# A change to a kernel

A Trainium2 kernel in raw Bass. Each change is traced through the code before it is run; then its result is given, and at the end why.

## The inputs

From the reference program:

~~~python
kernel_name = 'mk_macaron_d1_jaxref_r4_aebc8a'
_drawn_inputs = setup_inputs
def setup_inputs(seed: int=0):
    np.random.seed(seed)
    _w = jnp.asarray
    def _L0_attn_setup():
        import jax, jax.numpy as jnp
        import numpy as np
        NUM_HEADS = 16
        LN_EPS = 1e-05
        FEAT_EPS = 0.0001
        key = jax.random.key(seed)
        ks = jax.random.split(key, 4)
        B, L, D = (2, 512, 256)
        scale = 0.02
        return {'x': jax.random.normal(ks[0], (B, L, D), dtype=jnp.float32), 'Wqkv': jax.random.normal(ks[1], (3 * D, D), dtype=jnp.float32) * scale, 'bqkv': jnp.zeros((3 * D,), dtype=jnp.float32), 'Wout': jax.random.normal(ks[2], (D, D), dtype=jnp.float32) * scale, 'bout': jnp.zeros((D,), dtype=jnp.float32), 'gamma': jnp.ones((D,), dtype=jnp.float32), 'beta': jnp.zeros((D,), dtype=jnp.float32)}
    _L0_attn_in = _L0_attn_setup()
    def _L0_ffn_setup():
        import jax, jax.numpy as jnp
        import numpy as np
        BLOCK = 16
        _GRID = jnp.array([0.0, 0.5, 1.0, 1.5, 2.0, 3.0, 4.0, 6.0], dtype=jnp.float32)
        _MID = jnp.array([0.25, 0.75, 1.25, 1.75, 2.5, 3.5, 5.0], dtype=jnp.float32)
        def fp4_quant_dequant(x):
            shape = x.shape
            xb = x.reshape(shape[:-1] + (shape[-1] // BLOCK, BLOCK))
            scale = jnp.max(jnp.abs(xb), axis=-1, keepdims=True) / 6.0
            scale = jnp.maximum(scale, jnp.float32(1e-12))
            xn = xb / scale
            idx = jnp.searchsorted(_MID, jnp.abs(xn))
            q = _GRID[idx] * jnp.sign(xn) * scale
            return q.reshape(shape)
        def fp4_linear(x, w):
            xq = fp4_quant_dequant(x)
            wq = fp4_quant_dequant(w)
            return jnp.einsum('bsk,nk->bsn', xq, wq)
        key = jax.random.key(seed)
        k1, k2, k3, k4 = jax.random.split(key, 4)
        H, I = (256, 704)
        x = jax.random.normal(k1, (4, 1024, H), dtype=jnp.float32)
        w_gate = jax.random.normal(k2, (I, H), dtype=jnp.float32) * 0.02
        w_up = jax.random.normal(k3, (I, H), dtype=jnp.float32) * 0.02
        w_down = jax.random.normal(k4, (H, I), dtype=jnp.float32) * 0.02
        return {'x': x, 'w_gate': w_gate, 'w_up': w_up, 'w_down': w_down}
    _L0_ffn_in = _L0_ffn_setup()
    _d = {'L0_attn_x': _L0_attn_in['x'], 'L0_attn_Wqkv': _L0_attn_in['Wqkv'], 'L0_attn_bqkv': _L0_attn_in['bqkv'], 'L0_attn_Wout': _L0_attn_in['Wout'], 'L0_attn_bout': _L0_attn_in['bout'], 'L0_attn_gamma': _L0_attn_in['gamma'], 'L0_attn_beta': _L0_attn_in['beta'], 'L0_ffn_w_gate': _L0_ffn_in['w_gate'], 'L0_ffn_w_up': _L0_ffn_in['w_up'], 'L0_ffn_w_down': _L0_ffn_in['w_down']}
    _x0 = _d['L0_attn_x']
    _d['L0_attn_x'] = jax.random.normal(jax.random.fold_in(jax.random.key(seed), 1), (16, 1024, 256), dtype=_x0.dtype)
    del _x0
    return _d
def setup_inputs(seed=0):
    import zlib
    import numpy as np
    out = dict(_drawn_inputs(seed))
    spreads = {'L0_attn_bqkv': (0.0, 0.1),
     'L0_attn_bout': (0.0, 0.1),
     'L0_attn_gamma': (1.0, 0.2),
     'L0_attn_beta': (0.0, 0.1)}
    factors = {'L0_ffn_w_gate': 3.281, 'L0_ffn_w_up': 3.259, 'L0_ffn_w_down': 3.286}
    for name, (base, spread) in spreads.items():
        noise = np.random.default_rng([zlib.crc32(name.encode()), seed]).standard_normal(out[name].shape)
        drawn = base * np.exp(spread * noise) if base else spread * noise
        out[name] = jnp.asarray(drawn.astype(out[name].dtype))
    for name, factor in factors.items():
        out[name] = (out[name] * factor).astype(out[name].dtype)
    return out
~~~

## The kernel

This version passes the check below. Parts that the changes do not touch are left out, as marked.

~~~python
from contextlib import ExitStack
import concourse.bass as bass
from concourse import mybir
F32 = mybir.dt.float32
F16 = mybir.dt.float16
BF16 = mybir.dt.bfloat16
I16 = mybir.dt.int16
I32 = mybir.dt.int32
ALU = mybir.AluOpType
ACT = mybir.ActivationFunctionType
AXX = mybir.AxisListType.X
RMAX = bass.bass_isa.ReduceOp.max
P = 128
D = 256
DC = D // P
INNER = 704
# ... lines 17 to 21 left out
HEADS, E = 16, 16
# ... lines 23 to 37 left out
def over_block(ap, n):
    return ap.unsqueeze(2).to_broadcast([ap.shape[0], n, BLK])
def high_half(ap):
    return ap.bitcast(I16).rearrange("p (n two) -> p n two", two=2)[:, :, 1]
def column(ap, t):
    return ap[:, bass.ds(t, 1)]
def valid(t, n):
    return not isinstance(t, int) or 0 <= t < n
TURN = 8
ATTN_TURN = 4
def pipeline(eng, step, n, ahead, behind, turn=TURN):
    first, end = behind, n - ahead
    end -= (end - first) % turn
    for i in range(-ahead, first):
        step(i, i % 2)
    with eng.Fori(first, end - turn + 1, turn) as i:
        for k in range(turn):
            step(i + k, (first + k) % 2)
    for i in range(end, n + behind):
        step(i, i % 2)
def macaron(nc, x, wqkv, bqkv, wout, bout, gamma, beta, wg, wu, wd, out):
    B, L, _ = x.shape
    N = B * L // P
# ... lines 61 to 63 left out
    with ExitStack() as whole:
        def sem(name):
            return whole.enter_context(nc.semaphore(name))
        def sbuf(name, shape, dt=F32, scope=whole):
            return scope.enter_context(nc.sbuf_tensor(name, shape, dt))
# ... lines 69 to 80 left out
        prepare_ffn(nc, sem, sbuf, x_sb, wg, wu, wd, wgu_hi, wgu_lo, wd_hi, wd_lo, unscale, ident, ident16, minus_half, eps, minus_one, offsets)
        x_loaded, stored = sem("x_loaded"), sem("stored")
        attn_added = sem("attn_added")
        ffn_sems = {n: sem("ffn_" + n) for n in FFN_SEMS}
        for half in range(2):
            if half == 1:
                attention(nc, sem, sbuf, N, CH, x_sb, wqkv, bqkv, wout, bout, gamma, beta, ident, ident16,
                          minus_half, minus_one, eps, ffn_sems["added"], attn_added)
            ffn(nc, ffn_sems, sbuf, N, half, x_sb, x_t, out_t, wgu_hi, wgu_lo, wd_hi, wd_lo, unscale,
                minus_half, eps, minus_one, offsets, x_loaded, attn_added, stored)
def prepare_ffn(nc, sem, sbuf, x_sb, wg, wu, wd, wgu_hi, wgu_lo, wd_hi, wd_lo, unscale, ident, ident16, minus_half, eps, minus_one, offsets):
    NG = WT * XB
    ND = DC * HB
    with ExitStack() as scope:
        def sb(name, shape, dt=F32):
            return sbuf(name, shape, dt, scope)
# ... lines 97 to 118 left out
        ps = scope.enter_context(nc.psum_tensor("ps_prep", [P, 4, 1024], F16))
        loaded = [sem(f"w_loaded_{n}") for n in names]
        zeroed, ident_done = sem("prep_zeroed"), sem("ident_done")
        step, top_ready, gtop_ready = sem("prep_step"), sem("prep_top"), sem("prep_gtop")
        split_ready, t_done, t_copied = sem("prep_split"), sem("prep_transposed"), sem("prep_copied")
        val_ready, hi_ready = sem("prep_val"), sem("prep_hi")
# ... lines 125 to 193 left out
        def _(pe):
            pe.wait_ge(ident_done, 4)
            for s, (w, width, src, _) in enumerate(sets):
# ... lines 197 to 199 left out
                for j, a in enumerate(src):
                    last = nc.tensor.transpose(ps[:, s % 4, j * width:(j + 1) * width], a, ident16[:width, :width])
                last.then_inc(t_done, 1)
        @block.scalar
        def _(act):
            for w in range(3):
                act.wait_ge(val_ready, w + 1)
                if w < 2:
                    last = nc.scalar.activation(hi[w], value(w), ACT.Copy)
                else:
                    for a in (0, INNER):
                        last = nc.scalar.activation(hi[2][:, :, a:a + INNER], value(w), ACT.Copy)
                last.then_inc(hi_ready, 1)
# ... lines 213 to 215 left out
def round_to_fp4(nc, then, y, word, expo, magic, summed, q):
# ... lines 217 to 219 left out
    then(nc.vector.tensor_tensor(summed, word, magic, ALU.add))
# ... lines 221 to 224 left out
X_AHEAD = 4
W = INNER + D
def ffn(nc, S, sbuf, N, half, x_sb, x_t, out_t, wgu_hi, wgu_lo, wd_hi, wd_lo, unscale, minus_half, eps, minus_one, offsets,
        x_loaded, attn_added, stored):
    base, round_base = half * N, half * (N + X_AHEAD)
    AHEAD, BEHIND = 6, 6
    with ExitStack() as scope:
        def sb(name, shape, dt=F32):
            return sbuf(f"ffn{half}_{name}", shape, dt, scope)
        def pair(name, shape, dt=F32):
            return [sb(f"{name}{j}", shape, dt) for j in range(2)]
        def psum(name, shape, dt=F32):
            return scope.enter_context(nc.psum_tensor(f"ffn{half}_{name}", shape, dt))
# ... lines 238 to 261 left out
        def ready(eng, name, t, k=1, per=1):
            eng.wait_ge(S[name], (t + base) * per + k)
        def freed(eng, name, t, bufs, per=1):
            before = t + base - bufs + 1
            if not (isinstance(before, int) and before <= 0):
                eng.wait_ge(S[name], before * per)
        def turned(eng, name, t, par):
            eng.wait_ge(S[name + ("_even", "_odd")[par]], (t + base - par) * 8 + 16)
        def turned_before(eng, name, t, par):
            if not (isinstance(t + base, int) and t + base < 2):
# ... lines 272 to 274 left out
        def round_freed(eng, name, r, bufs):
            before = r + X_AHEAD + round_base - bufs + 1
            if not (isinstance(before, int) and before <= 0):
                eng.wait_ge(S[name], before)
# ... lines 279 to 285 left out
        def _(sp):
            def load(t):
                if not (isinstance(t, int) and t == 0):
# ... lines 289 to 291 left out
            def step(i, par):
                tx, th, tl, to = i + 2, i - 2, i + 14, i - 6
                even_odd = ("_even", "_odd")[par]
                if half == 0 and valid(tl, N):
# ... lines 296 to 308 left out
                if half == 1 and valid(to, N):
                    ready(sp, "added", to)
                    sp.sem_inc(S["turn"], 1)
                    sp.dma_start(out_t[to], x_sb[:, to, :]).then_inc(stored, 16)
            pipeline(sp, step, N, 14, BEHIND)
            if half == 1:
                sp.wait_ge(stored, 16 * N)
        @block.vector
        def _(dve):
            def step(i, par):
# ... lines 319 to 345 left out
                if valid(ta, N):
                    ready(dve, "down_done", ta)
                    ready(dve, "h_unscale", ta)
                    nc.vector.scalar_tensor_tensor(x_sb[:, ta, :], ps_down[:, 0:D], column(h_unscale, ta), x_sb[:, ta, :], ALU.mult, ALU.add).then_inc(S["added"], 1)
                if back:
# ... lines 351 to 355 left out
                    nc.vector.tensor_scalar(q[oth][:, back].bitcast(I16), odd[:, back].bitcast(I16), TO_CODE, TO_CODE, ALU.add, ALU.subtract).then_inc(S["q"], 1)
# ... lines 357 to 370 left out
                if valid(th, N):
                    ready(dve, "h_pow2", th)
                    nc.vector.tensor_scalar(h_rpow2[par][:].bitcast(I32), h_pow2[par][:].bitcast(I32), -1.0, RPOW2_BITS, ALU.mult, ALU.add).then_inc(S["h_rpow2"], 1)
            pipeline(dve, step, N, AHEAD, BEHIND)
        @block.gpsimd
        def _(pool):
            def step(i, par):
                th, tx, ts = i - 2, i + 2, i + 5
                oth = 1 - par
                if valid(ts, N):
                    ready(pool, "var", ts)
                    freed(pool, "xn", ts, 2)
                    nc.gpsimd.tensor_tensor(rstd[oth][:], var[oth][:], eps[:], ALU.add).then_inc(S["var_eps"], 1)
# ... lines 384 to 404 left out
        def _(act):
            def step(i, par):
                oth = 1 - par
                tg, ts, tm, tn = i, i - 1, i + 6, i + 5
# ... lines 409 to 417 left out
                if valid(tm, N):
                    if half == 0:
                        act.wait_ge(x_loaded, (tm + 1) * 16)
                    else:
                        act.wait_ge(attn_added, tm + 1)
                    freed(act, "shift", tm, 2)
                    nc.scalar.activation(scaled_x[:], x_sb[:, tm, :], ACT.Copy, scale=-1.0 / (16.0 * D), accum_out=neg_mean[par][:]).then_inc(S["neg_mean"], 1)
                if valid(tm, N):
                    ready(act, "neg_mean", tm)
                    freed(act, "var_eps", tm, 2)
                if valid(ts, N):
# ... lines 429 to 431 left out
                    nc.scalar.activation(column(h_unscale, ts), h_pow2[oth][:], ACT.Copy, scale=unscale[:, 2:3]).then_inc(S["h_unscale"], 1)
                if valid(tm, N):
                    nc.scalar.activation(squares[par][:], x_sb[:, tm, :], ACT.Square, bias=neg_mean[par][:], scale=1.0 / 16.0, accum_out=var[par][:]).then_inc(S["var"], 1)
# ... lines 435 to 445 left out
        def _(pe):
            def step(i, par):
                tg, td = i, i - 4
                if valid(tg, N):
# ... lines 450 to 453 left out
                    for s, (a, b) in enumerate(GU_SLICES):
                        for n, (c, w, k) in enumerate(terms):
                            last = nc.tensor.matmul(ps_gu[par][:, a:b], xT[par][:, c, :], w[:, k, a:b], start=(n == 0), stop=(n == len(terms) - 1))
                        if s == 1:
                            last.then_inc(S["gate_done"], 1)
                    last.then_inc(S["up_done"], 1)
                if valid(td, N):
# ... lines 461 to 463 left out
                    for n, (c, w) in enumerate(terms):
                        last = nc.tensor.matmul(ps_down[:, 0:D], hT[par][:, c, :], w[:, c, :], start=(n == 0), stop=(n == len(terms) - 1))
                    last.then_inc(S["down_done"], 1)
            pipeline(pe, step, N, AHEAD, BEHIND)
ATTN_SEMS = ("sums", "stats", "var", "rstd", "shift", "xn", "x_hi", "x_split", "turn", "xT_even", "xT_odd", "qk_done", "relu", "exp", "feat", "k_even", "k_odd",
             "q_feat", "q_rows", "v_done", "v_nat", "v_eo_even", "v_eo_odd", "kT_done", "k_nat", "scores_done", "masked", "kv_done", "kv_first", "kv_second",
             "mid", "before", "num_done", "den", "rden", "o_ready", "o_hi", "o_split", "oT_even", "oT_odd", "proj_done",
             "z_sums", "z_stats", "z_var", "z_rstd", "z_gamma", "x_beta")
SUB = P // 2
PAIRS = P // (2 * E)
VW = E + 1
def attention(nc, sem, sbuf, N, CH, x_sb, wqkv, bqkv, wout, bout, gamma, beta, ident, ident16, minus_half, minus_one, eps, ffn_added, attn_added):
    with ExitStack() as scope:
        def sb(name, shape, dt=F32, into=scope):
            return sbuf("attn_" + name, shape, dt, into)
        def pair(name, shape, dt=F32):
            return [sb(f"{name}{j}", shape, dt) for j in range(2)]
        def psum(name, shape, dt=F32, into=scope):
            return into.enter_context(nc.psum_tensor("attn_" + name, shape, dt))
        S = {n: sem("attn_" + n) for n in ATTN_SEMS}
        wqkv_hi = sb("wqkv_hi", [P, DC, 3 * D], F16)
        wqkv_lo = sb("wqkv_lo", [P, DC, 3 * D], F16)
        unscale = sb("unscale", [P, 2])
# ... lines 487 to 493 stand in the diff
        causal = sb("causal", [P, SUB])
        diag = sb("diag", [P, DC, 2 * PAIRS])
        even = sb("even", [P, 1])
        odd = sb("odd", [P, 1])
# ... lines 498 to 505 stand in the diff
                          v_bias, rows, causal, diag, even, odd, of_pair, of_pair_eps, z_eps, ones3, bout3, feat_eps, keep)
        AHEAD, BEHIND = 4, 4
        bn6 = sb("bn6", [P, 6])
        mv = pair("mv", [P, 2])
        rstd = pair("rstd", [P, 1])
        shift = pair("shift", [P, 1])
        xn = sb("xn", [P, D])
        x_hl = pair("x_hl", [P, 2 * D], F16)
        xT = pair("xT", [P, 2 * DC, P], F16)
        expo = pair("expo", [P, 2 * DC, P])
        q_feat = pair("q_feat", [P, DC, P])
        q_rows = pair("q_rows", [P, DC, 2, P])
        k_eo = pair("k_eo", [P, DC, 2, 2, SUB])
        k_nat = sb("k_nat", [P, D])
        v_nat = pair("v_nat", [P, 2, HEADS // 2, VW])
        v_eo = pair("v_eo", [P, 2, 2, HEADS // 2, VW])
        scores = sb("scores", [P, 2, DC, 2, 2, SUB])
        first, second = sb("first", [P, HEADS, VW]), sb("second", [P, HEADS, VW])
        mid = pair("mid", [P, HEADS, VW])
        before = pair("before", [P, HEADS, VW])
        den, rden = sb("den", [P, HEADS]), sb("rden", [P, HEADS])
        o = sb("o", [P, D])
# ... lines 528 to 536 left out
        ps_sc = psum("ps_sc", [P, 2, DC, 2, 2, SUB])
        ps_num = psum("ps_num", [P, HEADS, VW])
        ps_kv = psum("ps_kv", [P, 2, 512])
        set_up = sem("attn_set_up")
        SET_UP = 5
        block = scope.enter_context(nc.Block())
        def ready(eng, name, t, k=1, per=1):
            eng.wait_ge(S[name], t * per + k)
        def freed(eng, name, t, bufs, per=1):
            before = t - bufs + 1
            if not (isinstance(before, int) and before <= 0):
                eng.wait_ge(S[name], before * per)
        def half(s):
            return slice(s * SUB, (s + 1) * SUB)
        ps_kT, ps_v = ps_kT_v[:, 0:D], ps_kT_v[:, D:2 * D]
        def half_state(s):
            return ps_kv[:, s, 0:HEADS * VW].rearrange("p (h w) -> p h w", w=VW)
        def own_head():
            return diag[:].rearrange("p c h -> p (c h)").unsqueeze(2).to_broadcast([P, HEADS, VW])
# ... lines 556 to 559 left out
        def turned_before(eng, name, t, par):
            if not (isinstance(t, int) and t < 2):
                turned(eng, name, t - 2, par)
        @block.sync
        def _(sp):
            def step(i, par):
                tx, tv, to, oth = i + 2, i + 1, i - 1, 1 - par
                even_odd = ("_even", "_odd")[oth]
                if valid(tx, N):
                    ready(sp, "x_split", tx)
                    sp.sem_inc(S["turn"], 1)
                    freed(sp, "v_done", tx, 2)
                    sp.sem_inc(S["turn"], 1)
                    sp.dma_start_transpose(xT[par][:], x_hl[par][:]).then_inc(S["xT" + ("_even", "_odd")[par]], 16)
                if valid(tv, N):
                    ready(sp, "v_nat", tv)
                    sp.sem_inc(S["turn"], 1)
                    freed(sp, "num_done", tv, 2)
                    sp.sem_inc(S["turn"], 1)
                    for s in range(2):
                        for a in range(2):
                            sp.dma_start(v_eo[oth][half(a), s, a], v_nat[oth][half(s), a]).then_inc(S["v_eo" + even_odd], 16)
                if valid(to, N):
                    ready(sp, "o_split", to)
                    sp.sem_inc(S["turn"], 1)
                    freed(sp, "proj_done", to, 2)
                    sp.sem_inc(S["turn"], 1)
                    sp.dma_start_transpose(oT[oth][:], o_hl[oth][:]).then_inc(S["oT" + even_odd], 16)
            sp.wait_ge(set_up, SET_UP)
            pipeline(sp, step, N, AHEAD, BEHIND, ATTN_TURN)
        @block.vector
        def _(dve):
# ... lines 592 to 601 stand in the diff
                    freed(dve, "z_rstd", tz, 2)
                    nc.vector.bn_stats(z_bn6[:], ps_z[:, 0:D]).then_inc(S["z_sums"], 1)
                if valid(ts, N):
                    dve.wait_ge(ffn_added, ts + 1)
                    freed(dve, "stats", ts, 1)
                    freed(dve, "shift", ts, 2)
                    nc.vector.bn_stats(bn6[:], x_sb[:, ts, :]).then_inc(S["sums"], 1)
                if valid(tz, N):
                    ready(dve, "z_sums", tz)
                if valid(ta, N):
                    ready(dve, "x_beta", ta)
                    ready(dve, "z_rstd", ta)
                    ready(dve, "z_gamma", ta)
                    nc.vector.scalar_tensor_tensor(x_sb[:, ta, :], zg[:], z_rstd[par][:], x_sb[:, ta, :], ALU.mult, ALU.add).then_inc(attn_added, 1)
                if valid(tz, N):
                    nc.vector.bn_aggr(z_mv[oth][:], z_bn6[:]).then_inc(S["z_stats"], 1)
                if valid(ts, N):
                    ready(dve, "sums", ts)
                if valid(tf, N):
                    ready(dve, "v_done", tf)
                    freed(dve, "kv_done", tf, 2)
                    if not (isinstance(tf, int) and tf < 2):
                        placed(dve, tf - 2, oth)
                    nc.vector.scalar_tensor_tensor(v_nat[oth][:].rearrange("p a j w -> p (a j) w")[:, :, 0:E], blocks(ps_v), unscale[:, 0:1], blocks(v_bias[:]),
                                                   ALU.mult, ALU.add).then_inc(S["v_nat"], 1)
                if valid(ts, N):
                    nc.vector.bn_aggr(mv[par][:], bn6[:]).then_inc(S["stats"], 1)
# ... lines 629 to 640 stand in the diff
                if valid(tm, N):
                    ready(dve, "num_done", tm)
                    nc.vector.tensor_scalar(den[:], ps_num[:, :, E], 4.0 * FEAT_EPS, None, ALU.add).then_inc(S["den"], 1)
                    ready(dve, "den", tm)
                    nc.vector.reciprocal(rden[:], den[:]).then_inc(S["rden"], 1)
                    ready(dve, "rden", tm)
# ... lines 647 to 657 stand in the diff
        def _(pool):
            nc.gpsimd.memset(before[0][:], 0.0).then_inc(set_up, 1)
            for j in range(2):
                nc.gpsimd.memset(v_nat[j][:], 1.0).then_inc(set_up, 1)
                nc.gpsimd.memset(v_eo[j][:], 0.0).then_inc(set_up, 1)
            pool.wait_ge(set_up, SET_UP)
            def step(i, par):
                oth = 1 - par
                tn, tl, tb, to, tz = i + 3, i + 2, i - 2, i - 1, i - 3
                if valid(i, N):
                    ready(pool, "feat", i)
                    freed(pool, "scores_done", i, 2)
                if valid(tn, N):
# ... lines 671 to 676 stand in the diff
                    nc.gpsimd.tensor_scalar(k_eo[par][:, :, :, 1, :], k, FEAT_EPS, odd[:], ALU.add, ALU.mult).then_inc(S["k_odd"], 1)
                if valid(tn, N):
                    ready(pool, "var", tn)
                    nc.gpsimd.tensor_tensor(rstd[oth][:], rstd[oth][:], minus_half[:], ALU.pow).then_inc(S["rstd"], 1)
                if valid(tn, N):
                    ready(pool, "rstd", tn)
                if valid(tl, N):
                    ready(pool, "x_hi", tl)
                    nc.gpsimd.tensor_tensor(x_hl[par][:, D:], xn[:], x_hl[par][:, 0:D], ALU.subtract).then_inc(S["x_split"], 1)
                if valid(tn, N):
# ... lines 687 to 698 stand in the diff
                        pool.wait_ge(attn_added, tz - 1)
                    nc.gpsimd.tensor_tensor(z_rstd[oth][:], z_mv[oth][:, 1:2], z_eps[:], ALU.add).then_inc(S["z_var"], 1)
                    ready(pool, "z_var", tz)
                    nc.gpsimd.tensor_tensor(z_rstd[oth][:], z_rstd[oth][:], minus_half[:], ALU.pow).then_inc(S["z_rstd"], 1)
                if valid(to, N):
                    ready(pool, "o_hi", to)
                    nc.gpsimd.tensor_tensor(o_hl[oth][:, D:], o[:], o_hl[oth][:, 0:D], ALU.subtract).then_inc(S["o_split"], 1)
            pipeline(pool, step, N, AHEAD, BEHIND, ATTN_TURN)
        @block.scalar
        def _(act):
            def step(i, par):
                oth = 1 - par
                tn, tf, to = i + 3, i + 1, i - 1
                if valid(i, N):
                    ready(act, "kT_done", i)
                    freed(act, "kv_done", i, 1)
                    nc.scalar.activation(k_nat[:], ps_kT, ACT.Identity, bias=feat_eps[:]).then_inc(S["k_nat"], 1)
                if valid(i, N):
                    ready(act, "feat", i)
                    freed(act, "num_done", i, 2)
                    nc.scalar.activation(q_feat[par][:], expo[par][:, 0:DC, :], ACT.Identity, bias=feat_eps[:]).then_inc(S["q_feat"], 1)
                    for j in range(2):
                        last = nc.scalar.activation(q_rows[par][:, :, j, :], expo[par][:, 0:DC, :], ACT.Identity, bias=of_pair_eps[:, j:j + 1], scale=of_pair[:, j:j + 1])
                    last.then_inc(S["q_rows"], 1)
# ... lines 723 to 737 left out
                if valid(to, N):
                    ready(act, "o_ready", to)
                    turned_before(act, "oT", to, oth)
# ... lines 741 to 745 left out
        def _(pe):
            def step(i, par):
                oth = 1 - par
                tf, tn, to = i + 1, i - 1, i - 2
                if valid(i, N):
                    ready(pe, "feat", i)
                    ready(pe, "v_nat", i)
                    for c in range(DC):
                        last = nc.tensor.transpose(ps_kT[:, c * P:(c + 1) * P], expo[par][:, DC + c, :], ident[:])
                    last.then_inc(S["kT_done"], 1)
                if valid(tf, N):
                    turned(pe, "xT", tf, oth)
                    freed(pe, "feat", tf, 1)
                    terms = three_terms(xT[oth], wqkv_hi, wqkv_lo)
                    for col in range(2 * DC):
                        at = slice(col * P, (col + 1) * P)
                        nc.tensor.matmul(ps_qk[:, col, :], bqk3[:, at], ones3[:], start=True, stop=False)
                        for n, (aT, w) in enumerate(terms):
                            last = nc.tensor.matmul(ps_qk[:, col, :], w[:, at], aT, start=False, stop=(n == len(terms) - 1))
                    last.then_inc(S["qk_done"], 1)
                if valid(tf, N):
                    if valid(i, N):
                        ready(pe, "k_nat", i)
# ... lines 769 to 786 stand in the diff
                        pe.wait_ge(S["before"], tn)
                    ready(pe, "q_feat", tn)
                    placed(pe, tn, oth)
                    ready(pe, "masked", tn)
                    freed(pe, "o_ready", tn, 1)
                    for c in range(DC):
                        for s, st in enumerate((before, mid)):
                            nc.tensor.matmul(ps_num[half(s), c * 2 * PAIRS:(c + 1) * 2 * PAIRS, :], q_feat[oth][:, c, half(s)], st[oth][:, c * 2 * PAIRS:(c + 1) * 2 * PAIRS, :],
                                             start=True, stop=False, skip_group_check=True)
                        for j in range(PAIRS):
                            h = 2 * (c * PAIRS + j)
                            for s in range(2):
                                last = nc.tensor.matmul(ps_num[half(s), h:h + 2, :], scores[:, j // 2, c, s, j % 2, :], v_eo[oth][:, s, :, c * PAIRS + j, :],
                                                        start=False, stop=(j == PAIRS - 1), skip_group_check=True)
                    last.then_inc(S["num_done"], 1)
                if valid(i, N):
                    ready(pe, "k_odd", i)
                    ready(pe, "q_rows", i)
                    freed(pe, "masked", i, 1)
                    for c in range(DC):
                        for s in range(2):
# ... lines 808 to 813 stand in the diff
                    nc.tensor.matmul(ps_z[:, 0:D], ones3[:], bout3[:], start=True, stop=False)
                    terms = three_terms(oT[par], wout_hi, wout_lo)
                    for n, (aT, w) in enumerate(terms):
                        last = nc.tensor.matmul(ps_z[:, 0:D], aT, w, start=False, stop=(n == len(terms) - 1))
                    last.then_inc(S["proj_done"], 1)
            pe.wait_ge(set_up, SET_UP)
            pipeline(pe, step, N, AHEAD, BEHIND, ATTN_TURN)
def prepare_attention(nc, sem, sbuf, N, CH, wqkv, bqkv, wout, bout, gamma, beta, ident, ident16, wqkv_hi, wqkv_lo, unscale, wout_hi, wout_lo, o_scale, bqk3, one,
                      v_bias, rows, causal, diag, even, odd, of_pair, of_pair_eps, z_eps, ones3, bout3, feat_eps, keep):
    QT = 3 * DC
    with ExitStack() as scope:
        raw = sbuf("raw_qkvo", [P, QT + DC, D], F32, scope)
        raw_qkv, raw_out = raw[:, 0:QT, :], raw[:, QT:, :]
        hi = sbuf("qkvo_hi", [P, QT + DC, D], F16, scope)
        lo = sbuf("qkvo_lo", [P, QT + DC, D], F16, scope)
        top, gtop, pow2, up2 = [sbuf("qkvo_" + n, [P, 2], F32, scope) for n in ("top", "gtop", "pow2", "up2")]
        v_top, o_up, o_down = [sbuf("qkvo_" + n, [P, 1], F32, scope) for n in ("v_top", "o_up", "o_down")]
        bqk_rows = sbuf("bqk_rows", [3, 2 * D], F32, scope)
        spare3 = sbuf("spare3", [3, 2, 2 * D], F32, scope)
        part3 = sbuf("part3", [3, 2, 2 * D], BF16, scope)
        z_up, qk_up = sbuf("z_up", [P, 1], F32, scope), sbuf("qk_up", [P, 1], F32, scope)
        causal_all = sbuf("causal_all", [P, P], F32, scope)
        in_pair = sbuf("in_pair", [P, PAIRS], F32, scope)
        ps16 = scope.enter_context(nc.psum_tensor("ps_prep2_16", [P, 4, 1024], F16))
# ... lines 838 to 843 stand in the diff
        @block.sync
        def _(sp):
            sp.dma_start(raw_qkv, wqkv.rearrange("(t p) k -> p t k", p=P)).then_inc(loaded, 16)
            sp.dma_start(raw_out, wout.rearrange("(t p) k -> p t k", p=P)).then_inc(loaded, 16)
            sp.dma_start(bqk_rows[:], bqkv[0:2 * D].unsqueeze(0).to_broadcast([3, 2 * D])).then_inc(loaded, 16)
            for a in range(2):
                of_a = bqkv[2 * D:3 * D].rearrange("(j a e) -> a j e", a=2, e=E)[a]
                sp.dma_start(v_bias[:, a * P:(a + 1) * P].rearrange("p (j e) -> p j e", e=E), of_a.unsqueeze(0).to_broadcast([P, HEADS // 2, E])).then_inc(loaded, 16)
            for j, v in enumerate((bout, gamma, beta)):
                sp.dma_start(rows[:, j, :], v.unsqueeze(0).to_broadcast([P, D])).then_inc(loaded, 16)
        @block.gpsimd
        def _(pool):
            nc.gpsimd.memset(causal_all[:], 1.0).then_inc(filled, 1)
            nc.gpsimd.memset(diag[:], 1.0).then_inc(filled, 1)
# ... lines 858 to 863 stand in the diff
                                    pattern=[[1, P]], channel_multiplier=-1).then_inc(causal_ready, 1)
            nc.gpsimd.affine_select(out=diag[:], in_=diag[:], compare_op=ALU.is_ge, fill=0.0, base=0,
                                    pattern=[[0, DC], [-E, 2 * PAIRS]], channel_multiplier=1).then_inc(chosen, 1)
            pool.wait_ge(chosen, 1)
            nc.gpsimd.affine_select(out=diag[:], in_=diag[:], compare_op=ALU.is_ge, fill=0.0, base=E - 1,
                                    pattern=[[0, DC], [E, 2 * PAIRS]], channel_multiplier=-1).then_inc(diag_ready, 1)
            nc.gpsimd.memset(keep[:].rearrange("p (b c) -> p b c", c=CH)[:, :, 0:1], 0.0).then_inc(done, 1)
            pool.wait_ge(top_ready, 1)
            nc.gpsimd.partition_all_reduce(gtop[:], top[:], P, RMAX).then_inc(gtop_ready, 1)
        @block.vector
        def _(dve):
            n_step = 0
            def then(ins):
                nonlocal n_step
                n_step += 1
                ins.then_inc(step, 1)
                dve.wait_ge(step, n_step)
            dve.wait_ge(loaded, 16 * LOADS)
            parts = (slice(0, QT), slice(QT, QT + DC))
            for w, at in enumerate(parts):
                last = nc.vector.tensor_reduce(top[:, w:w + 1], raw[:, at, :].rearrange("p t k -> p (t k)"), AXX, ALU.max, apply_absolute_value=True)
            last.then_inc(top_ready, 1)
            then(nc.vector.tensor_reduce(v_top[:], v_bias[:], AXX, ALU.max, apply_absolute_value=True))
            dve.wait_ge(causal_ready, 1)
            for a in range(2):
                at = slice(a * SUB, (a + 1) * SUB)
                nc.vector.tensor_copy(causal[at], causal_all[at, at]).then_inc(done, 1)
            dve.wait_ge(diag_ready, 1)
            nc.vector.tensor_reduce(even[:], diag[:].rearrange("p c (j a) -> p c a j", a=2)[:, 0, 0, :], AXX, ALU.max).then_inc(even_ready, 1)
            nc.vector.tensor_reduce(in_pair[:], diag[:, 0, :].rearrange("p (j a) -> p j a", a=2), AXX, ALU.max).then_inc(pair_ready, 1)
            dve.wait_ge(pair_ready, 1)
            then(nc.vector.tensor_tensor(of_pair[:], in_pair[:, 0:2], in_pair[:, 2:4], ALU.add))
            nc.vector.tensor_scalar(of_pair_eps[:], of_pair[:], FEAT_EPS, None, ALU.mult).then_inc(done, 1)
            dve.wait_ge(even_ready, 1)
            nc.vector.tensor_scalar(odd[:], even[:], -1.0, 1.0, ALU.mult, ALU.add).then_inc(done, 1)
            dve.wait_ge(gtop_ready, 1)
            then(nc.vector.tensor_scalar(pow2[:], gtop[:], 1e-30, None, ALU.max))
            then(nc.vector.scalar_tensor_tensor(o_down[:], pow2[:, 0:1], float(D), v_top[:], ALU.mult, ALU.add))
            for p2 in (pow2, o_down):
                then(nc.vector.tensor_scalar(p2[:].bitcast(I32), p2[:].bitcast(I32), EXP_MASK, None, ALU.bitwise_and))
            then(nc.vector.reciprocal(up2[:], pow2[:]))
            then(nc.vector.reciprocal(o_up[:], o_down[:]))
            then(nc.vector.tensor_scalar(unscale[:, 0:1], pow2[:, 0:1], 1.0 / WS, None, ALU.mult))
            nc.vector.tensor_scalar(unscale[:, 1:2], pow2[:, 0:1], -1.0 / WS, None, ALU.mult).then_inc(done, 1)
            nc.vector.tensor_scalar(o_scale[:, 0:1], o_up[:], WS, None, ALU.mult).then_inc(done, 1)
            then(nc.vector.tensor_scalar(o_down[:], o_down[:], 1.0 / WS, None, ALU.mult))
# ... lines 910 to 915 stand in the diff
                    then(nc.vector.tensor_copy(part[:, k], v))
                    then(nc.vector.tensor_tensor(v, v, part[:, k], ALU.subtract))
                then(nc.vector.tensor_scalar(rest, part[:, 0], ident[0:3, 0:1], None, ALU.mult))
# ... lines 919 to 928 stand in the diff
                then(nc.vector.tensor_copy(h, values))
                nc.vector.tensor_tensor(l, values, h, ALU.subtract).then_inc(split_ready, 1)
        sets = []
        for w, ts in enumerate((range(QT), range(QT, QT + DC))):
            for part, dst in zip((hi, lo), ((wqkv_hi, wqkv_lo), (wout_hi, wout_lo))[w]):
                sets += [(w, part[:, t, :], dst, n) for n, t in enumerate(ts)]
        @block.tensor
        def _(pe):
            for n, (w, src, _, _) in enumerate(sets):
                pe.wait_ge(split_ready, w + 1)
                if n >= 4:
                    pe.wait_ge(t_copied, n - 3)
                for c in range(DC):
                    last = nc.tensor.transpose(ps16[:, n % 4, c * P:(c + 1) * P], src[:, c * P:(c + 1) * P], ident16[:])
                last.then_inc(t_done, 1)
        @block.scalar
        def _(act):
            for n, (w, _, dst, col) in enumerate(sets):
                act.wait_ge(t_done, n + 1)
                for c in range(DC):
                    src, cols = ps16[:, n % 4, c * P:(c + 1) * P], dst[:, c, col * P:(col + 1) * P]
                    if w == 0 and col >= 2 * DC:
                        src = src.rearrange("p (j a e) -> p j a e", a=2, e=E)
                        cols = dst[:, c, 2 * D:3 * D].rearrange("p (a j e) -> p j a e", a=2, e=E)[:, (col - 2 * DC) * PAIRS:(col - 2 * DC + 1) * PAIRS]
                    last = nc.scalar.activation(cols, src, ACT.Copy)
                last.then_inc(t_copied, 1)
# ... lines 955 to 972 left out
~~~

## The check

Each version is built for the chip and then run in the instruction-level simulator with its race detector on. The run must end, and the outputs must be finite and agree with the reference within bounds. A version can fail by a data race, a semaphore race, a deadlock, NaN or inf, wrong values, a read of memory that it has not written, or a refusal by the build. The simulator fills memory that was never written with NaN and refuses most reads of bytes that still belong to an earlier tile. The race detector takes semaphore waits and drains, with what follows from them, as order. Queue order serves between TensorE's matmuls and transposes, except in the row-tile case below; on another engine it does not order a compute instruction's write after an earlier compute instruction's read, whatever the distance. It also counts as data races, when nothing orders them, two engines on one PSUM bank and 32-partition quadrant, reads included; two matmuls from different row tiles of one tiling mode into one bank and quadrant; and two Pool instructions in which different Q7 cores both read or both write the same 16 partitions, the cores being counted from each operand's start partition. A wait on an engine's compute instruction covers its earlier compute instructions. Most reads of SBUF or PSUM bytes last written under another tensor's name are refused, padding included.

## Change 1, to the kernel above

~~~diff
--- before.py
+++ after.py
@@ -487,7 +487,7 @@
         wout_hi = sb("wout_hi", [P, DC, D], F16)
         wout_lo = sb("wout_lo", [P, DC, D], F16)
         o_scale = sb("o_scale", [P, 2])
-        bqk3 = sb("bqk3", [3, 2 * D], BF16)
+        bqk3 = sb("bqk3", [P, 2 * D], BF16)
         one = sb("one", [P, 1])
         v_bias = sb("v_bias", [P, D])
         rows = sb("rows", [P, 3, D])
@@ -498,8 +498,8 @@
         of_pair = sb("of_pair", [P, 2])
         of_pair_eps = sb("of_pair_eps", [P, 2])
         z_eps = sb("z_eps", [P, 1])
-        ones3 = sb("ones3", [3, P], BF16)
-        bout3 = sb("bout3", [3, D], BF16)
+        ones3 = sb("ones3", [P, P], BF16)
+        bout3 = sb("bout3", [P, D], BF16)
         feat_eps = sb("feat_eps", [P, 1])
         keep = sb("keep", [P, N])
         prepare_attention(nc, sem, sbuf, N, CH, wqkv, bqkv, wout, bout, gamma, beta, ident, ident16, wqkv_hi, wqkv_lo, unscale, wout_hi, wout_lo, o_scale, bqk3, one,
@@ -592,10 +592,10 @@
             def step(i, par):
                 oth = 1 - par
                 ts, tf, tm, tz, ta = i + 4, i + 1, i - 1, i - 3, i - 4
-                if valid(tm, N):
-                    ready(dve, "scores_done", tm)
-                    nc.vector.tensor_tensor(scores[:].rearrange("p g c s j q -> p (g c s j) q"), ps_sc[:].rearrange("p g c s j q -> p (g c s j) q"),
-                                            causal[:].unsqueeze(1).to_broadcast([P, 4 * PAIRS, SUB]), ALU.mult).then_inc(S["masked"], 1)
+                if valid(i, N) and not (isinstance(i, int) and i == 0):
+                    ready(dve, "mid", tm)
+                    freed(dve, "num_done", i, 2)
+                    nc.vector.scalar_tensor_tensor(before[par][:], mid[oth][:], column(keep, i), second[:], ALU.mult, ALU.add).then_inc(S["before"], 1)
                 if valid(tz, N):
                     ready(dve, "proj_done", tz)
                     freed(dve, "z_stats", tz, 1)
@@ -629,12 +629,6 @@
                 if valid(tz, N):
                     ready(dve, "z_stats", tz)
                     nc.vector.scalar_tensor_tensor(zg[:], ps_z[:, 0:D], z_mv[oth][:, 0:1], rows[:, 1, :], ALU.subtract, ALU.mult).then_inc(S["z_gamma"], 1)
-                if valid(i, N):
-                    ready(dve, "kv_done", i)
-                    freed(dve, "mid", i, 1)
-                    nc.vector.tensor_tensor(first[:], half_state(0), own_head(), ALU.mult).then_inc(S["kv_first"], 1)
-                if valid(i, N) and not (isinstance(i, int) and i == N - 1):
-                    nc.vector.scalar_tensor_tensor(second[:], half_state(1), column(keep, i + 1), own_head(), ALU.mult, ALU.mult).then_inc(S["kv_second"], 1)
                 if valid(tf, N):
                     ready(dve, "exp", tf)
                     nc.vector.scalar_tensor_tensor(expo[oth][:], ps_qk[:], unscale[:, 0:1], expo[oth][:], ALU.mult, ALU.max).then_inc(S["feat"], 1)
@@ -647,11 +641,17 @@
                     freed(dve, "o_split", tm, 1)
                     nc.vector.scalar_tensor_tensor(o[:].rearrange("p (h e) -> p h e", e=E), ps_num[:, :, 0:E], o_scale[:, 0:1],
                                                    rden[:].unsqueeze(2).to_broadcast([P, HEADS, E]), ALU.mult, ALU.mult).then_inc(S["o_ready"], 1)
+                if valid(i, N):
+                    ready(dve, "scores_done", i)
+                    nc.vector.tensor_tensor(scores[:].rearrange("p g c s j q -> p (g c s j) q"), ps_sc[:].rearrange("p g c s j q -> p (g c s j) q"),
+                                            causal[:].unsqueeze(1).to_broadcast([P, 4 * PAIRS, SUB]), ALU.mult).then_inc(S["masked"], 1)
+                if valid(i, N):
+                    ready(dve, "kv_done", i)
+                    freed(dve, "mid", i, 1)
+                    nc.vector.tensor_tensor(first[:], half_state(0), own_head(), ALU.mult).then_inc(S["kv_first"], 1)
                 if valid(i, N) and not (isinstance(i, int) and i == N - 1):
-                    ready(dve, "mid", i)
-                    ready(dve, "kv_second", i)
-                    freed(dve, "num_done", i + 1, 2)
-                    nc.vector.scalar_tensor_tensor(before[oth][:], mid[par][:], column(keep, i + 1), second[:], ALU.mult, ALU.add).then_inc(S["before"], 1)
+                    freed(dve, "before", i, 1)
+                    nc.vector.scalar_tensor_tensor(second[:], half_state(1), column(keep, i + 1), own_head(), ALU.mult, ALU.mult).then_inc(S["kv_second"], 1)
             dve.wait_ge(set_up, SET_UP)
             pipeline(dve, step, N, AHEAD, BEHIND, ATTN_TURN)
         @block.gpsimd
@@ -671,6 +671,12 @@
                     ready(pool, "stats", tn)
                     freed(pool, "xn", tn, 2)
                     nc.gpsimd.tensor_tensor(rstd[oth][:], mv[oth][:, 1:2], eps[:], ALU.add).then_inc(S["var"], 1)
+                if valid(to, N):
+                    ready(pool, "kv_first", to)
+                    if not (isinstance(to, int) and to == 0):
+                        pool.wait_ge(S["before"], to)
+                    freed(pool, "num_done", to, 2)
+                    nc.gpsimd.tensor_tensor(mid[oth][:], before[oth][:], first[:], ALU.add).then_inc(S["mid"], 1)
                 if valid(i, N):
                     k = expo[par][:, DC:2 * DC, :].rearrange("p c (s t) -> p c s t", s=2)
                     nc.gpsimd.tensor_scalar(k_eo[par][:, :, :, 0, :], k, FEAT_EPS, even[:], ALU.add, ALU.mult).then_inc(S["k_even"], 1)
@@ -687,12 +693,6 @@
                     nc.gpsimd.tensor_scalar(shift[oth][:], mv[oth][:, 0:1], -1.0, rstd[oth][:], ALU.mult, ALU.mult).then_inc(S["shift"], 1)
                 if valid(tb, N):
                     nc.gpsimd.tensor_tensor(x_sb[:, tb, :], x_sb[:, tb, :], rows[:, 2, :], ALU.add).then_inc(S["x_beta"], 1)
-                if valid(i, N):
-                    ready(pool, "kv_first", i)
-                    if not (isinstance(i, int) and i == 0):
-                        pool.wait_ge(S["before"], i)
-                    freed(pool, "num_done", i, 2)
-                    nc.gpsimd.tensor_tensor(mid[par][:], before[par][:], first[:], ALU.add).then_inc(S["mid"], 1)
                 if valid(tz, N):
                     ready(pool, "z_stats", tz)
                     if not (isinstance(tz, int) and tz < 2):
@@ -769,18 +769,6 @@
                     for n, (aT, w) in enumerate(terms):
                         last = nc.tensor.matmul(ps_v, aT, w[:, 2 * D:3 * D], start=(n == 0), stop=(n == len(terms) - 1))
                     last.then_inc(S["v_done"], 1)
-                if valid(i, N):
-                    ready(pe, "k_nat", i)
-                    ready(pe, "v_nat", i)
-                    freed(pe, "kv_first", i, 1)
-                    if not (isinstance(i, int) and i == 0):
-                        pe.wait_ge(S["kv_second"], i)
-                    for c in range(DC):
-                        for s in range(2):
-                            own = v_nat[par][half(s), :, c * PAIRS:(c + 1) * PAIRS, :].rearrange("p a j w -> p j a w")
-                            last = nc.tensor.matmul(half_state(s)[:, c * 2 * PAIRS:(c + 1) * 2 * PAIRS, :].rearrange("p (j a) w -> p j a w", a=2),
-                                                    k_nat[half(s), c * P:(c + 1) * P], own, start=True, stop=True)
-                    last.then_inc(S["kv_done"], 1)
                 if valid(tn, N):
                     ready(pe, "mid", tn)
                     if not (isinstance(tn, int) and tn == 0):
@@ -808,6 +796,18 @@
                             for g in range(2):
                                 last = nc.tensor.matmul(ps_sc[:, g, c, s], k_eo[par][half(g), c, s], q_rows[par][half(g), c, :, half(s)], start=True, stop=True)
                     last.then_inc(S["scores_done"], 1)
+                if valid(i, N):
+                    ready(pe, "k_nat", i)
+                    ready(pe, "v_nat", i)
+                    freed(pe, "kv_first", i, 1)
+                    if not (isinstance(i, int) and i == 0):
+                        pe.wait_ge(S["kv_second"], i)
+                    for c in range(DC):
+                        for s in range(2):
+                            own = v_nat[par][half(s), :, c * PAIRS:(c + 1) * PAIRS, :].rearrange("p a j w -> p j a w")
+                            last = nc.tensor.matmul(half_state(s)[:, c * 2 * PAIRS:(c + 1) * 2 * PAIRS, :].rearrange("p (j a) w -> p j a w", a=2),
+                                                    k_nat[half(s), c * P:(c + 1) * P], own, start=True, stop=True)
+                    last.then_inc(S["kv_done"], 1)
                 if valid(to, N):
                     turned(pe, "oT", to, par)
                     freed(pe, "z_gamma", to, 1)
@@ -838,6 +838,7 @@
         step, top_ready, gtop_ready, split_ready = sem("qkv_step"), sem("qkv_top"), sem("qkv_gtop"), sem("qkv_split")
         loaded, filled, chosen, done = sem("attn_w_loaded"), sem("attn_filled"), sem("attn_chosen"), sem("attn_consts")
         t_done, t_copied, diag_ready, even_ready = sem("attn_w_T"), sem("attn_w_copied"), sem("attn_diag"), sem("attn_even")
+        zero_rows = sem("attn_zero_rows")
         causal_ready, pair_ready = sem("attn_causal"), sem("attn_pairs")
         LOADS = 8
         block = scope.enter_context(nc.Block())
@@ -858,6 +859,8 @@
             nc.gpsimd.memset(keep[:], 1.0).then_inc(filled, 1)
             nc.gpsimd.memset(feat_eps[:], FEAT_EPS).then_inc(done, 1)
             nc.gpsimd.memset(ones3[:], 1.0).then_inc(done, 1)
+            nc.gpsimd.memset(bqk3[:], 0.0).then_inc(zero_rows, 1)
+            nc.gpsimd.memset(bout3[:], 0.0).then_inc(zero_rows, 1)
             nc.gpsimd.memset(one[:], 1.0).then_inc(done, 1)
             pool.wait_ge(filled, 3)
             nc.gpsimd.affine_select(out=causal_all[:], in_=causal_all[:], compare_op=ALU.is_ge, fill=0.0, base=0,
@@ -910,6 +913,7 @@
             then(nc.vector.tensor_scalar(o_scale[:, 1:2], pow2[:, 1:2], 1.0 / WS, o_down[:], ALU.mult, ALU.mult))
             then(nc.vector.reciprocal(z_up[:], o_scale[:, 1:2]))
             then(nc.vector.tensor_scalar(z_eps[:], z_up[:], LN_EPS, z_up[:], ALU.mult, ALU.mult))
+            dve.wait_ge(zero_rows, 2)
             def three_parts(dst, v, n):
                 rest, part = spare3[:, 0, 0:n], part3[:, 0:2, 0:n]
                 for k in range(2):
@@ -919,10 +923,10 @@
                 then(nc.vector.scalar_tensor_tensor(rest, part[:, 1], ident[0:3, 1:2], rest, ALU.mult, ALU.add))
                 then(nc.vector.scalar_tensor_tensor(dst, v, ident[0:3, 2:3], rest, ALU.mult, ALU.add))
             then(nc.vector.tensor_scalar(spare3[:, 1, 0:D], rows[0:3, 0, :], z_up[0:3], None, ALU.mult))
-            three_parts(bout3[:], spare3[:, 1, 0:D], D)
+            three_parts(bout3[0:3, :], spare3[:, 1, 0:D], D)
             then(nc.vector.reciprocal(qk_up[:], unscale[:, 0:1]))
             then(nc.vector.tensor_scalar(spare3[:, 1, :], bqk_rows[:], 1.0, qk_up[0:3], ALU.add, ALU.mult))
-            three_parts(bqk3[:], spare3[:, 1, :], 2 * D)
+            three_parts(bqk3[0:3, :], spare3[:, 1, :], 2 * D)
             for w, at in enumerate(parts):
                 values, h, l = [a[:, at, :].rearrange("p t k -> p (t k)") for a in (raw, hi, lo)]
                 then(nc.vector.tensor_scalar(values, values, up2[:, w:w + 1], WS, ALU.mult, ALU.mult))
~~~

### Trace

1. The hunks in order.
- `bqk3`, `ones3` and `bout3` grow from 3 to 128 partitions, BF16, with the same bytes per partition.
- DVE: `masked` leaves the head of the step (tile `tm`), and the `before` update for tile `i` takes that place, reading `mid[oth]`, `keep` and `second`.
- DVE: `kv_first` and `kv_second` leave the middle.
- DVE tail: now `masked` for tile `i`, `kv_first(i)`, then `freed(dve, "before", i, 1)` and `kv_second(i)`. The old `before` block goes, with its waits on `mid`, `kv_second` and `num_done`.
- Pool: `mid` moves from tile `i` to tile `to = i - 1`, earlier in the step.
- PE: the `kv_done` block moves behind the scores.
- Preparation: a semaphore `zero_rows`, two memsets, a DVE wait for 2, and destinations cut to `[0:3, :]`.

2. Wide constants. Do the matmuls against `ones3[:]` now read unwritten rows? `ones3` is filled by `memset(ones3[:], 1.0)` over all 128 partitions. `bqk3[:]` and `bout3[:]` are set to 0.0 over all rows, each adding 1 to `zero_rows`. DVE waits `zero_rows, 2` before `three_parts` writes rows 0 to 2. Rows 3 to 127 contribute 1 x 0, so the sums are unchanged. Both increments come from Pool and the threshold is their total, so no partial count meets it. The allocator already reserved those bytes on all partitions, so there is no growth. This closes.

3. Does the new DVE order deadlock? Take i = 5. DVE first waits `mid >= 5`, which is tile 4 on Pool in step 5. Pool there needs `feat >= 6` (tile 5, DVE step 4), `scores_done >= 4` (PE step 3), `stats` for tile 8 (DVE step 4, where ts = 8), `xn >= 7` (ACT step 3), `kv_first >= 5` (DVE step 4), `before >= 4` (DVE step 4) and `num_done >= 3`. All lie behind DVE step 5. DVE also waits `num_done >= 4`, tile 3, in PE step 4. That needs `masked >= 4` (DVE step 3) and `mid >= 4` (Pool step 4). This closes.

4. The rest of step 5. DVE waits `v_done` for tile 6 and `num_done >= 5`. PE step 5 issues v for tile 6 after `k_nat(5)`, then num(4), which needs `mid >= 5`, `before >= 4`, `masked >= 5` (DVE step 4) and `o_ready >= 4`. Scores(5) needs `masked >= 5` and `k_odd(5)`, which Pool issues after `mid(4)`. The kv block needs `kv_first >= 5` and `kv_second >= 5`, both from DVE step 4. DVE then receives `scores_done >= 6` and `kv_done >= 6`. No cycle appears.

5. First and last trips. At i = 0 there is no `before` update, `freed(dve, "before", 0, 1)` computes 0 and is skipped, and `kv_first` becomes 1. At i = 1 Pool makes `mid(0)` from `before[0]`, which was memset, and DVE then makes `before[1]`, count 1. At i = N - 1 `before` reaches N - 1 and `kv_second` is omitted, leaving it at N - 1. Pool makes `mid(N-1)` in step N, needing `before >= N - 1`, and PE num(N-1) in step N needs the same count. The counts agree.

6. The single `scores` buffer: can `masked(i)` overwrite what PE still reads? Num(i-1) reads tile i-1's scores. DVE has already passed `ready(dve, "num_done", tm)` in the same step, so the write follows that read. `ps_sc` is rewritten only after `freed(pe, "masked", i, 1)`. This closes.

7. `mid`, `before` and `first`. `before(i)` overwrites the buffer read by `mid(i-2)` on Pool and num(i-2) on PE. DVE waits `mid >= i` and `num_done >= i - 1`, which cover both. `mid(i-1)` overwrites tile i-3's buffer. Its DVE reader was `before(i-2)`, covered by Pool's `before >= i - 1`. Its PE reader is covered by `num_done >= i - 2`. `first` is rewritten after `mid >= i`. These close.

8. `ps_kv` occupies two banks. PE rewrites them after `kv_first >= i` and `kv_second >= i`, and DVE reads them after `kv_done >= i + 1`. There is no same-bank overlap.

9. `second`, write after read. `before(i)` reads it and the tail of step i rewrites it. `freed(dve, "before", i, 1)` waits `before >= i`, the count that `before(i)` itself produces. This is closed by the added wait.

10. `second`, read after write. The last DVE instruction of step 4 is `scalar_tensor_tensor(second[:], half_state(1), ...).then_inc(S["kv_second"], 1)`, making the count 5. The first of step 5 is `scalar_tensor_tensor(before[par][:], mid[oth][:], column(keep, i), second[:], ...)`. Before the diff `ready(dve, "kv_second", i)` stood between such a pair, and it was removed. Do the two remaining waits imply completion of `second`?

11. `mid >= 5` comes from Pool's `mid(4)`, which waits `kv_first >= 5`. That increment belongs to the DVE instruction in front of the `second` write, and a wait covers only that instruction and earlier ones. Pool's other waits in step 5 before `mid` reach back to `feat(5)` and `stats(8)`, both earlier in DVE step 4, plus `scores_done >= 4`, `xn >= 7`, `before >= 4` and `num_done >= 3`. `num_done >= 4` (tile 3) is in PE step 4, whose queue had required only `kv_second >= 4`.

12. Who waits for `kv_second >= 5`? Only the PE kv block of step 5, whose `kv_done` DVE awaits at the tail of step 5, after the read. Nothing orders the write of `second` before its read. The engine is the same, and the Trainium skill's Vector page says its DRAIN does not make a same-engine read-after-write safe without a semaphore: a consecutive reader can see stale data. No DVE instruction lies between these two. The overlap is all of `second`, and it recurs at every tile from i = 1.

13. Weighing. Constants, counts, deadlock and the other buffers close. The fault left is the unordered write and read of `second` on DVE, present on every schedule and first met at i = 1 of the attention pass. Wrong values could follow on silicon, but the race detector meets the unordered pair first. The forecast is a data race.

Verdict before the run: it fails with a data race (chance of passing: 8 in 100).

### Result

The version failed with a data race.

~~~text
RaceCondition: Single-core race (core 0)
READ(attn_second) without proper synchronization with prior op WRITE(attn_second) which is DVE instruction #1792, but this READ is only synchronized with DVE instructions through #1791.
Prior Instruction I-4544 : DVE TensorScalarPtr out=[dt.float32@attn_second_set:[[272, 128], [1, 272]]] in=[dt.float32@attn_ps_kv_set+512:[[1024, 128], [1, 272]], dt.float32@attn_keep_set+1:[[128, 128], [1, 1]], dt.float32@attn_diag_set:[[16, 128], [1, 16], [0, 17]]] op0=AluOpType.mult reverse0=False op1=AluOpType.mult reverse1=False apply_transpose=False is_tensor_scalar_addr=False is_scalar_tensor_tensor=True is_tensor_tensor_scan=False negate_second_output=False  update:S[attn_kv_second]++1
Current Instruction I-4546 : DVE TensorScalarPtr wait:S[attn_mid]>=1 out=[dt.float32@attn_before1_set:[[272, 128], [1, 272]]] in=[dt.float32@attn_mid0_set:[[272, 128], [1, 272]], dt.float32@attn_keep_set+1:[[128, 128], [1, 1]], dt.float32@attn_second_set:[[272, 128], [1, 272]]] op0=AluOpType.mult reverse0=False op1=AluOpType.add reverse1=False apply_transpose=False is_tensor_scalar_addr=False is_scalar_tensor_tensor=True is_tensor_tensor_scan=False negate_second_output=False  update:S[attn_before]++1
~~~

## Trying a fix

Steps 10 to 12 found it. Write I-4544 (DVE #1792, updating `attn_kv_second`) precedes read I-4546, whose printed wait is `attn_mid>=1`; synchronization reaches only #1791. The removed `kv_second` wait must return before `before(i)`, now for tile `tm`.

~~~diff
--- before.py
+++ after.py
@@ -595,4 +595,5 @@
                 if valid(i, N) and not (isinstance(i, int) and i == 0):
                     ready(dve, "mid", tm)
+                    ready(dve, "kv_second", tm)
                     freed(dve, "num_done", i, 2)
                     nc.vector.scalar_tensor_tensor(before[par][:], mid[oth][:], column(keep, i), second[:], ALU.mult, ALU.add).then_inc(S["before"], 1)
~~~

The added wait asks for `kv_second >= i`, the count made by the tail of DVE step i - 1, so the write of `second` completes before its read. That increment precedes the wait on DVE, so no cycle arises; at i = N - 1 the count is exactly N - 1. The other buffers retrace cleanly. The remaining risk is a race hidden behind the first one, resting on left-out waits around `expo` or `o_hl`. Chance of passing: 88 in 100.

The patched version passed the check.

The pass confirms that `ready(dve, "kv_second", tm)` closes the race and that no further fault shows; the patched version was not run on a chip. It cures the fault: at tile `i` it asks for count `i`, made by the write itself, and adds no order beyond what the read needs. No part of the change is given up. The `expo` and `o_hl` doubts rested on left-out lines, and the pass met no fault there. The printed lines show no second place to mend.

## Why change 1 failed

The deciding rule is the check's: waits and drains give order, and, as the message shows, the DVE queue did not order this read after the write in front of it. Before the change `ready(dve, "kv_second", i)` ordered these two instructions. A chip could be harmed too: the Trainium skill's VectorE page measures stale data between consecutive DVE instructions with no semaphore, among them the tail of a tile just written.

The trace in hindsight. The forecast was right, and for the right cause. Steps 10 to 12 decided it.

Step 11 is false in one number. It says that the PE queue before num(3) "had required only `kv_second >= 4`". The change puts the kv block behind the `num_done` matmuls, so ahead of num(3) the queue has passed only step 3's kv block, with `kv_second >= 3`. The true bound is weaker, and the finding stands.

The patched version keeps the wide constants, the moved `before`, `mid` and kv blocks and the tail order. Its pass settles steps 2, 6 and 8 as far as the check goes. The trace named no second fault, and the run showed none.

To carry over. When a reader is moved from behind its own semaphore wait to a new place, check that some remaining wait or drain covers the very instruction that wrote its input. A chain through another engine may stop one DVE instruction short, as `mid` did through `kv_first`.
